# A change to a kernel

A Trainium2 kernel in raw Bass. Each change is traced through the code before it is run; then its result is given, and at the end why.

## The inputs

From the reference program:

~~~python
kernel_name = 'mk_xattn_ffn_d1_seqx_r8_4f8848'
~~~

The reference program's inputs, by name, type and shape:

~~~text
x: float32 [4, 256, 256]
ctx_1024: float32 [4, 256, 128]
L0_xattn_in_proj_w: float32 [256, 128]
L0_xattn_conv_w: float32 [256, 4]
L0_xattn_conv_b: float32 [256]
L0_xattn_x_proj_w: float32 [40, 256]
L0_xattn_dt_proj_w: float32 [256, 8]
L0_xattn_dt_proj_b: float32 [256]
L0_xattn_A_log: float32 [256, 16]
L0_xattn_D: float32 [256]
L0_ffn_sw1: float32 [2, 256, 176]
L0_ffn_sb1: float32 [2, 176]
L0_ffn_sw2: float32 [2, 176, 256]
L0_ffn_sb2: float32 [2, 256]
L0_ffn_rw1: float32 [32, 256, 176]
L0_ffn_rb1: float32 [32, 176]
L0_ffn_rw2: float32 [32, 176, 256]
L0_ffn_rb2: float32 [32, 256]
L0_ffn_router_w: float32 [256, 32]
L0_ffn_router_b: float32 [32]
~~~

## The kernel

This version passes the check below. Parts that the changes do not touch are left out, as marked.

~~~python
from contextlib import ExitStack
import concourse.bass as bass
from concourse import mybir
F32 = mybir.dt.float32
F32R = mybir.dt.float32r
BF16 = mybir.dt.bfloat16
ALU = mybir.AluOpType
ACT = mybir.ActivationFunctionType
AX = mybir.AxisListType
P = 128
B, L, DX = 4, 256, 256
DC_IN = 128
KD = DX // P
NS, DR, KC = 16, 8, 4
NR, NSH, HID, TOPK = 32, 2, 176, 6
NT_S = -(-NSH * HID // P)
NT_R = NR * HID // P
NT = NT_S + NT_R
PAIRS = [[0, 1], [2]] + [[t, t + 1] for t in range(NT_S, NT, 2)]
# ... lines 20 to 25 stand in the diff
LOWEST = -3.0e38
HUGE = 3.0e38
WCH = 4
NW = -(-NT // WCH)
PAR = {}
_at = 0
for _name, _n in (("win", DX), ("cw", KD * KC), ("cb", KD), ("xall", KD * NXA), ("dtw", DX), ("dtb", KD),
                  ("alog", KD * NS), ("dd", KD), ("rw", KD * NR), ("rb", NR), ("b1", NT), ("ident", P)):
    PAR[_name] = (_at, _at + _n)
# ... lines 35 to 44 stand in the diff
    for _k in range(KD):
        _u = 2 * _c + _k
        UNITS += [(("decay", _c, _k), max(_u - 1, 0)), (("bu", _c, _k), _u), (("scan", _c, _k), _u),
# ... lines 48 to 58 stand in the diff
    HEAD += [(("decay", _c, _k), 0) for _k in range(KD)] + [(("bu", _c, _k), 0) for _k in range(KD)]
    HEAD += [(n, 0) for n in ((), ("stats",), ("rs1", "nb1"), ("zz",), ("ez1",), ("ez2",), ("ez3",), ("zmul",))[_c]]
    HEAD += [(("scan", _c, _k), 0) for _k in range(KD)]
    HEAD += [(("C", _c), 0)] + [(("prod", _c, _k), 0) for _k in range(KD)] + [(("piece", _c), 0)]
# ... lines 63 to 74 stand in the diff
            return ctx.enter_context(nc.sbuf_tensor(name, shape, dt))
        def ps(name, shape, dt=F32):
# ... lines 77 to 84 stand in the diff
        w1l = sb("w1l", [P, NT, KD * P], F32R)
# ... lines 86 to 92 stand in the diff
        win, cb, dtb, dd, rb, b1, ident = (pv(n) for n in ("win", "cb", "dtb", "dd", "rb", "b1", "ident"))
        xall = pv("xall").rearrange("p (k m) -> p k m", k=KD)
        cw = pv("cw").rearrange("p (k m) -> p k m", k=KD)
# ... lines 96 to 102 stand in the diff
        st6 = sb("st6", [P, KD, 6])
        mv = sb("mv", [P, KD, 2])
        rs1 = sb("rs1", [P, KD])
        nb1 = sb("nb1", [P, KD])
        cv = sb("cv", [P, KD, L])
        e1 = sb("e1", [P, KD, L])
# ... lines 109 to 113 left out
        sz = sb("sz", [P, KD, L])
# ... lines 115 to 118 left out
        x1 = sb("x1", [P, 2, KD, L])
# ... lines 120 to 124 left out
        xh = sb("xh", [P, 2, KD, L], F32R)
        xl = sb("xl", [P, 2, KD, L], F32R)
        lg = sb("lg", [P, 2, NR + 2])
        m8 = sb("m8", [P, 2, 8])
        nm = sb("nm", [P, 2])
        sink = sb("sink", [P, 1])
        rep = sb("rep", [P, 2, NR + 2])
        ex = sb("ex", [P, 2, NR])
        mask = sb("mask", [P, 2, NR])
        em = sb("em", [P, 2, NR])
# ... lines 135 to 160 stand in the diff
                                                                                        "dve_router_step"))
        act_front_step, act_z_step = sem("act_front_step"), sem("act_z_step")
        aexp_done, aneg_done, const_done = sem("aexp_done"), sem("aneg_done"), sem("const_done")
# ... lines 164 to 172 stand in the diff
        def wait_w2(eng, b, p):
            eng.wait_ge(ld_w2[p % RING], b * (16 * NP // RING) + 16 * (p // RING + 1))
        class Steps:
            def __init__(self, eng, s, per):
                self.eng, self.s, self.n, self.per, self.base = eng, s, per, per, 0
            def start(self, b):
                assert self.n == self.per, self.n
                self.n, self.base = 0, b * self.per
            def did(self, ins):
                ins.then_inc(self.s, 1)
                self.n += 1
            def wait(self):
                self.eng.wait_ge(self.s, self.base + self.n)
            def then(self, ins):
                self.did(ins)
                self.wait()
        def run(eng, pair, step):
            def beside(b, p, this=True, later=True):
                return ([(n, b + 1) for n, at in THIS if this and at == p] +
                        [(n, b + 2) for n, at in NEXT if later and at == p])
            for name, b in HEAD:
                step(name, b)
            for p in range(SKEW):
                pair(0, p, OPEN[p])
            with eng.Fori(0, B - 2) as i:
                for p in range(SKEW, NP):
# ... lines 199 to 205 left out
            for p in range(SKEW, NP):
                pair(B - 1, p, [])
        def before(b, p, d):
            return (b, p - d) if p >= d else (b - 1, p - d + NP)
        def exists(b, p, d):
            return not (type(b) is int and b == 0 and p < d)
        def split(b, p):
            return p in SPLIT or (type(b) is int and b == B - 1)
        def nth_split(b, p):
            return b * len(SPLIT) + sum(split(b, q) for q in range(p + 1))
        def first(b):
            return type(b) is int and b == 0
        def products(b, c):
            return (pr, ya)[c % 2] if first(b) else (pr if c else ya)
        @block.sync
        def _(eng):
            eng.dma_start(par[:, 0:NPAR_EARLY], par_d[:, 0:NPAR_EARLY]).then_inc(ld_early, 16)
            eng.dma_start(ctxT[:, 0], ctx_d[:, 0]).then_inc(ld_early, 16)
            eng.dma_start(xr[:, 0], xr_d[:, 0]).then_inc(ld_xr, 16)
            eng.dma_start(par[:, NPAR_EARLY:], par_d[:, NPAR_EARLY:]).then_inc(ld_par, 16)
            eng.dma_start(small[:], small_d).then_inc(ld_par, 16)
            eng.dma_start(selbc[:], selbc_d).then_inc(ld_sel, 16)
            for b in range(2):
                eng.dma_start(x1[:, b], xT_d[:, :, b, :]).then_inc(ld_xT, 16)
            for i in range(NW):
                a, e = i * WCH, min(NT, (i + 1) * WCH)
# ... lines 232 to 267 stand in the diff
            return bb if type(b) is int and b < 2 else misc
        @block.tensor
        def _(pe):
            def sum_states(c):
                for k in range(KD):
                    for j in range(2):
                        if j == 0:
                            pe.wait_ge(S["prod_done"], c * KD + k + 1)
                        mm = pe.matmul(acc[:, k, :], ident, (pr, ya)[c % 2][:, k, j * L:(j + 1) * L],
                                       start=c + k + j == 0, stop=c == NC - 1 and j == 1, skip_group_check=True)
                mm.then_inc(S["y_added"], 1)
            def step(name, b):
                if name[0] == "B":
# ... lines 281 to 283 left out
                    else:
                        if first(b):
                            pe.wait_ge(ld_sel, 16)
                        pe.wait_ge(S["bcs_done"], b + 1)
                        pe.wait_ge(S["sp_done"], b + 1)
                    for j in range(2):
                        mm = pe.matmul(bb[:, j, :], selbc[:, 2 * c + j:2 * c + j + 1].broadcast_to([96, P]), bcs[:],
                                       start=True, stop=True)
                    mm.then_inc(S["b_ready"], 1)
                elif name[0] == "C":
# ... lines 294 to 296 left out
                    for j in range(2):
                        n = NS + 2 * c + j
                        mm = pe.matmul(cc[:, j, :], selbc[:, n:n + 1].broadcast_to([96, P]), bcs[:],
                                       start=True, stop=True)
                    mm.then_inc(S["c_ready"], 1)
                elif name[0] == "sum":
                    sum_states(name[1])
                elif name == "xin":
# ... lines 305 to 314 stand in the diff
                        pe.wait_ge(ld_par, 32)
                    pe.wait_ge(S["u_done"], b + 1)
                    for k in range(KD):
                        mm = pe.matmul(cc[0:NXA, 0, :], xall[:, k, :], u[:, k, :], start=k == 0, stop=k == KD - 1)
                    mm.then_inc(S["xall_done"], 1)
                elif name == "dt":
                    pe.wait_ge(S["dtl_done"], b + 1)
                    for k in range(KD):
                        mm = pe.matmul(bb[:, k, :], dtw[:, k * P:(k + 1) * P], dtl, start=True, stop=True)
# ... lines 324 to 330 stand in the diff
                    mm.then_inc(S["mean_done"], 1)
                elif name == "var":
                    pe.wait_ge(S["sq_done"], b + 1)
# ... lines 334 to 339 stand in the diff
                        for k in range(KD):
# ... lines 341 to 353 stand in the diff
                    pe.wait_ge(S["w2l_done"], nth_split(b, p))
                else:
                    pe.wait_ge(S["hg_done"], b * NP + p + 1)
                    wait_w2(pe, b, p)
                if p == 0:
                    pe.wait_ge(S["ot_done"], b + 1)
                for i, t in enumerate(PAIRS[p]):
                    for k in range(KD):
                        one = slice(k * P, (k + 1) * P)
# ... lines 363 to 369 stand in the diff
                                           skip_group_check=True)
                mm.then_inc(S["l2_done"], 1)
                if p == B2_AT:
                    for k in range(KD):
                        pe.matmul(acc[:, k, :], b2x[:, k * P:(k + 1) * P], gT[:], start=False, stop=False,
                                  skip_group_check=True)
# ... lines 376 to 402 stand in the diff
                if exists(b, p, SKEW):
                    second_layer(*before(b, p, SKEW))
                for name, at in beside:
                    if name in BEHIND:
                        step(name, at)
            run(pe, pair, step)
            for p in range(NP - SKEW, NP):
                second_layer(B - 1, p)
        @block.scalar
        def _(act):
            fr, zs = Steps(act, act_front_step, 3), Steps(act, act_z_step, 3)
            act.preload_act_table_set("natural_log_exp_and_others")
            todo = list(range(NW))
            def split_w1(n):
                for i in todo[:n]:
                    a, e = i * WCH, min(NT, (i + 1) * WCH)
                    act.wait_ge(ld_w1[i % 2], 16 * (i // 2 + 1))
                    act.activation(w1h[:, a:e, :].rearrange("p t m -> p (t m)"), stage[:, i % 2, 0:(e - a) * KD * P],
                                   ACT.Copy).then_inc(w1h_done, 1)
                del todo[:n]
            def step(name, b):
                if name == "cv0":
                    fr.start(b)
                    if first(b):
# ... lines 427 to 429 left out
                    act.wait_ge(S["xin_done"], b + 1)
                    for k in range(KD):
                        ins = act.activation(cv[:, k, :], xin(b)[:, k, :], ACT.Identity, scale=cw[:, k, KC - 1:KC],
                                             bias=cb[:, k:k + 1])
                    ins.then_inc(S["cv0_done"], 1)
                elif name == "econv":
                    act.wait_ge(S["conv_done"], b + 1)
                    act.activation(e1[:], cv[:], ACT.Exp, scale=-1.0).then_inc(S["econv_done"], 1)
                elif name == "usig":
                    if first(b):
                        act.wait_ge(ld_par, 32)
                        act.activation(aneg[:], pv("alog"), ACT.Exp).then_inc(aexp_done, 1)
                    act.wait_ge(S["uclip_done"], b + 1)
                    fr.then(act.activation(e1[:], e1[:], ACT.Ln))
                    act.activation(e1[:], e1[:], ACT.Exp, scale=-1.0).then_inc(S["usig_done"], 1)
                    if first(b):
                        split_w1(1)
                elif name == "dtl":
                    act.wait_ge(S["xall_done"], b + 1)
                    act.activation(dtl, cc[NBC:NXA, 0, :], ACT.Copy).then_inc(S["dtl_done"], 1)
                    if first(b):
                        split_w1(1)
                elif name == "sp":
                    act.wait_ge(S["dt_done"], b + 1)
                    for k in range(KD):
                        ins = act.activation(sp[:, k, :], bb[:, k, :], ACT.Abs, bias=dtb[:, k:k + 1])
                    fr.then(ins)
                    fr.did(act.activation(sp[:], sp[:], ACT.Exp, scale=-1.0))
                    for k in range(KD):
                        act.activation(v[:, k, :], bb[:, k, :], ACT.Relu, bias=dtb[:, k:k + 1])
                    fr.wait()
                    act.activation(sp[:], sp[:], ACT.Ln, bias=1.0).then_inc(S["sp_done"], 1)
                elif name[0] == "decay":
# ... lines 463 to 465 left out
                    else:
                        act.wait_ge(S["delta_done"], b + 1)
                        if first(b):
                            act.wait_ge(aneg_done, 1)
                    for j in range(2):
                        n = k * NS + 2 * c + j
                        ins = act.activation(dA[:, k, j * L + 1:(j + 1) * L], delta[:, k, 1:L], ACT.Exp,
                                             scale=aneg[:, n:n + 1])
                    ins.then_inc(S["da_ready"], 1)
# ... lines 475 to 478 left out
                elif name == "rs1":
                    zs.start(b)
                    act.wait_ge(S["aggr_done"], b + 1)
                    zs.then(act.activation(rs1[:], mv[:, :, 1], ACT.Ln, bias=epsc[:]))
                    act.activation(rs1[:], rs1[:], ACT.Exp, scale=-0.5).then_inc(S["rs1_done"], 1)
# ... lines 484 to 490 stand in the diff
                    act.wait_ge(S["zz_done"], b + 1)
                    act.wait_ge(S["u_done"], b + 1)
                    zs.did(act.activation(ez[:], sz[:], ACT.Exp, scale=-1.0))
                elif name == "ez2":
                    zs.wait()
                    zs.did(act.activation(ez[:], ez[:], ACT.Ln, bias=1.0))
                elif name == "ez3":
                    zs.wait()
                    act.activation(ez[:], ez[:], ACT.Exp, scale=-1.0).then_inc(S["ez_done"], 1)
                elif name == "r2":
                    act.wait_ge(S["var_done"], b + 1)
                    act.activation(r2, misc[:, 0, :], ACT.Ln, bias=epsc[:]).then_inc(S["lnvar_done"], 1)
                    act.wait_ge(S["lnvar_done"], b + 1)
                    act.activation(r2, r2, ACT.Exp, scale=-0.5).then_inc(S["r2_done"], 1)
# ... lines 505 to 510 stand in the diff
                        ins = act.activation(ex[:, t, :], lg[:, t, 0:NR], ACT.Exp, bias=nm[:, t:t + 1])
                    ins.then_inc(S["ex_done"], 1)
            def pair(b, p, beside):
                if first(b) and p < SKEW:
# ... lines 515 to 521 stand in the diff
                if split(b, p):
# ... lines 523 to 544 stand in the diff
            dve.memset(lg[:], LOWEST).then_inc(S["ot_done"], 1)
            dve.memset(g34[:], 1.0 / NSH).then_inc(S["stored"], 16)
            def step(name, b):
                if name == "taps":
                    fr.start(b)
                    if first(b):
                        dve.wait_ge(ld_early, 32)
                    dve.wait_ge(S["xin_done"], b + 1)
                    dve.wait_ge(S["cv0_done"], b + 1)
                    for s in range(1, KC):
                        if s > 1:
                            fr.wait()
                        for k in range(KD):
                            ins = dve.scalar_tensor_tensor(cv[:, k, s:], xin(b)[:, k, 0:L - s],
                                                           cw[:, k, KC - 1 - s:KC - s], cv[:, k, s:],
                                                           ALU.mult, ALU.add)
                            if s < KC - 1:
                                fr.did(ins)
                    ins.then_inc(S["conv_done"], 1)
                elif name == "uclip":
                    dve.wait_ge(S["econv_done"], b + 1)
                    dve.tensor_scalar(e1[:], e1[:], BIG, 1.0, ALU.min, ALU.add).then_inc(S["uclip_done"], 1)
# ... lines 567 to 573 stand in the diff
                    dve.tensor_tensor(u[:], cv[:], e1[:], ALU.mult).then_inc(S["u_done"], 1)
                elif name == "split":
                    dve.wait_ge(S["xall_done"], b + 1)
                    fr.then(dve.tensor_copy(bcs[:], cc[0:96, 0, :]))
                    fr.then(dve.tensor_tensor(bcr, cc[0:96, 0, :], bcs[:], ALU.subtract))
                    fr.then(dve.tensor_copy(bcm, bcr))
                    dve.tensor_copy(bcs[32:64, :], bcm[32:64, :])
                    dve.tensor_tensor(bcs[64:96, :], bcr[64:96, :], bcm[64:96, :],
                                      ALU.subtract).then_inc(S["bcs_done"], 1)
                elif name == "delta":
                    dve.wait_ge(S["sp_done"], b + 1)
                    fr.then(dve.tensor_tensor(delta[:], v[:], sp[:], ALU.add))
                    dve.tensor_tensor(du[:], delta[:], u[:], ALU.mult).then_inc(S["delta_done"], 1)
                elif name[0] == "bu":
# ... lines 588 to 593 left out
                    dve.tensor_tensor(bu[:, k, :].rearrange("p (j l) -> p j l", j=2), bb[:],
                                      du[:, k:k + 1, :].broadcast_to([P, 2, L]), ALU.mult).then_inc(S["bu_done"], 1)
                elif name[0] == "scan":
# ... lines 597 to 600 left out
                    dve.tensor_tensor_scan(bu[:, k, :], dA[:, k, :], bu[:, k, :], 0.0, ALU.mult,
                                           ALU.add).then_inc(S["scan_done"], 1)
                elif name[0] == "prod":
                    c, k = name[1:]
                    dve.wait_ge(S["c_ready"], b * NC + c + 1)
                    if c > 1:
                        if first(b):
                            dve.wait_ge(S["y_added"], c - 1)
                        else:
                            dve.wait_ge(S["y_folded"], ((b - 1) * NC + c - 2) * KD + k + 1)
                    dve.wait_ge(S["scan_done"], (b * NC + c) * KD + k + 1)
                    dve.tensor_tensor(products(b, c)[:, k, :], bu[:, k, :], cc[:].rearrange("p a b -> p (a b)"),
# ... lines 613 to 621 stand in the diff
                        ins = dve.bn_aggr(mv[:, k, :], st6[:, k, :])
                    ins.then_inc(S["aggr_done"], 1)
                elif name == "nb1":
                    dve.wait_ge(S["rs1_done"], b + 1)
                    dve.scalar_tensor_tensor(nb1[:], mv[:, :, 0], -1.0, rs1[:], ALU.mult,
                                             ALU.mult).then_inc(S["nb1_done"], 1)
                elif name == "zmul":
                    dve.wait_ge(S["ez_done"], b + 1)
                    dve.tensor_tensor(sz[:], sz[:], ez[:], ALU.mult).then_inc(S["zmul_done"], 1)
                elif name == "x1":
                    bk.start(b)
                    if first(b):
                        dve.wait_ge(S["y_added"], NC)
                    else:
                        dve.wait_ge(S["y_folded"], b * NC * KD)
                    dve.wait_ge(ld_xT, b * 16 + 16)
                    ysum = acc if first(b) else y
                    for k in range(KD):
                        bk.did(dve.scalar_tensor_tensor(y[:, k, :], u[:, k, :], dd[:, k:k + 1], ysum[:, k, :], ALU.mult,
                                                        ALU.add))
                    bk.wait()
                    dve.wait_ge(S["zmul_done"], b + 1)
                    bk.then(dve.tensor_tensor(y, y, sz[:], ALU.mult))
                    dve.tensor_tensor(x1[:, b % 2], y, x1[:, b % 2], ALU.add).then_inc(S["x1_done"], 1)
                elif name == "centre":
                    dve.wait_ge(S["mean_done"], b + 1)
                    bk.then(dve.tensor_tensor(xc, x1[:, b % 2], misc[:, 0:1, :].broadcast_to([P, KD, L]), ALU.subtract))
                    dve.tensor_tensor(sq, xc, xc, ALU.mult).then_inc(S["sq_done"], 1)
                elif name == "norm":
# ... lines 651 to 653 left out
                    bk.then(dve.tensor_scalar(n1, n2, -0.5, 1.5, ALU.mult, ALU.add))
                    bk.then(dve.tensor_tensor(n2, n1, r2, ALU.mult))
                    dve.tensor_tensor(xs, xc, n2.rearrange("p (o l) -> p o l", o=1).broadcast_to([P, KD, L]),
                                      ALU.mult).then_inc(S["xs_done"], 1)
                elif name == "xl":
                    dve.wait_ge(S["xh_done"], b + 1)
                    dve.tensor_tensor(xl[:, b % 2], xs, xh[:, b % 2].bitcast(F32), ALU.subtract).then_inc(S["xl_done"], 1)
                elif name == "top":
                    own.start(b)
                    dve.wait_ge(S["logits_done"], b + 1)
                    own.then(dve.tensor_tensor(lg[:, :, 0:NR], misc[:, :, 0:NR],
                                              rb.rearrange("p (o n) -> p o n", o=1).broadcast_to([P, 2, NR]), ALU.add))
                    dve.memset(sink[:], 0.0)
                    for t in range(2):
                        own.did(dve.max(m8[:, t, :], lg[:, t, 0:NR]))
                    own.wait()
                    dve.tensor_scalar(nm[:], m8[:, :, 0], -1.0, None, ALU.mult).then_inc(S["nm_done"], 1)
                elif name == "gates":
                    own.then(dve.memset(m8[:, :, TOPK:8], LOWEST))
                    dve.memset(sink[:], 0.0)
                    for t in range(2):
                        own.did(dve.match_replace(rep[:, t, :], m8[:, t, :], lg[:, t, :], HUGE))
                    own.wait()
                    own.then(dve.tensor_tensor(mask[:], rep[:, :, 0:NR], lg[:, :, 0:NR], ALU.not_equal))
                    dve.wait_ge(S["ex_done"], b + 1)
                    own.then(dve.tensor_tensor(em[:], ex[:], mask[:], ALU.mult))
# ... lines 680 to 697 stand in the diff
                if exists(b, p, 1) and split(*before(b, p, 1)):
                    lower_h(*before(b, p, 1))
                if p == SKEW - 1 and exists(b, p, SKEW):
                    final(*before(b, p, SKEW)[:1])
                for name, at in beside:
                    step(name, at)
# ... lines 704 to 710 stand in the diff
                dve.tensor_tensor(x1[:, b % 2], acc[:], x1[:, b % 2], ALU.add).then_inc(S["ot_done"], 1)
            run(dve, pair, step)
            lower_h(B - 1, NP - 1)
            final(B - 1)
        @block.gpsimd
        def _(pool):
            todo = list(range(NW))
            def split_w1(n):
                for i in todo[:n]:
                    a, e = i * WCH, min(NT, (i + 1) * WCH)
                    pool.wait_ge(w1h_done, i + 1)
                    pool.tensor_tensor(w1l[:, a:e, :].rearrange("p t m -> p (t m)"),
                                       stage[:, i % 2, 0:(e - a) * KD * P],
                                       w1h[:, a:e, :].rearrange("p t m -> p (t m)").bitcast(F32),
                                       ALU.subtract).then_inc(w1l_done, 1)
# ... lines 726 to 746 left out
            def pair(b, p, beside):
                for name, at in beside:
                    step(name, at)
                if split(b, p):
                    n = len(PAIRS[p])
                    pool.wait_ge(S["w2h_done"], nth_split(b, p))
                    pool.tensor_tensor(w2l[:, p % 4, 0:n, :], w2[:, p % RING, 0:n, :],
                                       w2h[:, p % 4, 0:n, :].bitcast(F32), ALU.subtract).then_inc(S["w2l_done"], 1)
            run(pool, pair, step)
def kernel(**inputs):
    import ml_dtypes
    import numpy as np
    import concourse.bacc as bacc
    from concourse.bass_utils import run_bass_kernel_spmd
    def get(n):
        return np.asarray(inputs[n])
    def halves(a):
        return a.reshape((KD, P) + a.shape[1:]).swapaxes(0, 1)
    x = get("x")
    xa = {k: get("L0_xattn_" + k) for k in ("in_proj_w", "conv_w", "conv_b", "x_proj_w", "dt_proj_w", "dt_proj_b",
                                            "A_log", "D")}
    ff = {k: get("L0_ffn_" + k) for k in ("sw1", "sb1", "sw2", "sb2", "rw1", "rb1", "rw2", "rb2", "router_w",
                                          "router_b")}
    f32 = x.dtype
# ... lines 771 to 783 stand in the diff
    par = np.zeros((P, NPAR), f32)
    def put(name, a):
        par[:, PAR[name][0]:PAR[name][1]] = a.reshape(P, -1)
    put("win", xa["in_proj_w"].T)
    put("xall", np.concatenate([xp[:, :, DR:]] * 3 + [xp[:, :, :DR]], axis=2))
# ... lines 789 to 793 left out
    put("dd", halves(xa["D"]))
    put("rw", halves(ff["router_w"]))
    put("rb", np.broadcast_to(ff["router_b"], (P, NR)))
    put("b1", b1.reshape(NT, P).T)
    put("ident", np.eye(P, dtype=f32))
# ... lines 799 to 806 stand in the diff
        "in_xr": halves(x.transpose(1, 0, 2)).swapaxes(1, 2),
        "in_ctx": get("ctx_1024").transpose(2, 0, 1),
        "in_par": par,
# ... lines 810 to 823 stand in the diff
~~~

## The check

Each version is built for the chip and then run in the instruction-level simulator with its race detector on. The run must end, and the outputs must be finite and agree with the reference within bounds. A version can fail by a data race, a semaphore race, a deadlock, NaN or inf, wrong values, a read of memory that it has not written, or a refusal by the build. The simulator fills memory that was never written with NaN and refuses most reads of bytes that still belong to an earlier tile.

## Change 1, to the kernel above

~~~diff
--- before.py
+++ after.py
@@ -20,6 +20,9 @@
 NP = len(PAIRS)
 NPR = NT_R // 2
 NC = NS // 2
+NSINGLE = NR // 2
+REM = HID - P
+NREM = NR * REM // P
 NBC = 3 * 2 * NS
 NXA = NBC + DR
 EPS = 1e-5
@@ -35,10 +38,13 @@
     _at += _n
 NPAR = _at
 NPAR_EARLY = PAR["cb"][1]
-TURN_AT = 1
+ZB = 4
+GRING = 4
 SKEW = 3
 RING = 6
 B2_AT = 4
+SINGLE0 = NP - NPR
+REMPARTS = 10
 UNITS = []
 for _c in range(NC):
     UNITS += [(("B", _c), 2 * _c), (("C", _c), 2 * _c + 1)]
@@ -48,11 +54,18 @@
                   (("prod", _c, _k), _u), (("fold", _c, _k), _u)]
 ZGATE = [("stats", 2), ("rs1", 3), ("nb1", 4), ("zz", 5), ("ez1", 6), ("ez2", 7), ("ez3", 8), ("zmul", 10)]
 BACK = [("yfold", 16), ("x1", 17), ("mean", 18), ("centre", 19), ("var", 20), ("r2", 20), ("norm", 20), ("logits", 21),
-        ("xh", 21), ("xl", 21), ("top", 21), ("ex", 22), ("gates", 22)]
+        ("xh", 21), ("xl", 21), ("top", 21), ("ex", 22), ("gates", 22), ("turn", 23)]
 THIS = UNITS + ZGATE + BACK
 NEXT = [("xin", 14), ("cv0", 15), ("taps", 16), ("econv", 17), ("uclip", 17), ("usig", 18), ("u", 19), ("xall", 20),
         ("dtl", 21), ("split", 21), ("dt", 21), ("sp", 22), ("delta", 23)]
-BEHIND = ("mean", "logits", "xall", "dt")
+BEHIND = ("mean", "logits", "xall", "dt", "turn")
+SEGMENTS = []
+for _e in range(NR):
+    _at = _e * REM
+    while _at < (_e + 1) * REM:
+        _to = min((_e + 1) * REM, (_at // P + 1) * P)
+        SEGMENTS.append((_e, _at // P, _at % P, _to - _at))
+        _at = _to
 HEAD = [(n, 0) for n in ("xin", "cv0", "taps", "econv", "uclip", "usig", "u", "xall", "dtl", "dt", "split", "sp", "delta")]
 for _c in range(NC):
     HEAD += [(("B", _c), 0)]
@@ -63,12 +76,12 @@
     HEAD += [(("sum", _c - 1), 0)] if _c else []
 HEAD += [("rest", 0), ("xin", 1), ("cv0", 1), (("sum", NC - 1), 0), ("x1", 0), ("taps", 1), ("mean", 0), ("centre", 0),
          ("econv", 1), ("uclip", 1), ("usig", 1), ("var", 0), ("r2", 0), ("norm", 0), ("u", 1), ("xh", 0), ("logits", 0),
-         ("xl", 0), ("top", 0), ("ex", 0), ("gates", 0)]
+         ("xl", 0), ("top", 0), ("ex", 0), ("gates", 0), ("turn", 0)]
 OPEN = [[("xall", 1), ("dtl", 1), ("split", 1)], [("dt", 1), ("sp", 1), ("delta", 1)],
         [(n, 1) for q in range(SKEW) for n, at in THIS if at == q]]
 SPLIT = []
 BIG = 2.0 ** 63
-def xattn_ffn_kernel(nc: bass.Bass, xT_d, xr_d, ctx_d, par_d, small_d, w1_d, w2_d, selg_d, selbc_d, out_d):
+def xattn_ffn_kernel(nc: bass.Bass, xT_d, xr_d, ctx_d, par_d, small_d, w1_d, w2_d, selbc_d, gates_d, out_d):
     ctx = ExitStack()
     with ctx:
         def sb(name, shape, dt=F32):
@@ -77,8 +90,8 @@
             return ctx.enter_context(nc.psum_tensor(name, shape, dt))
         def sem(name):
             return ctx.enter_context(nc.semaphore(name))
-        xr = sb("xr", [P, B, KD, DX])
-        ctxT = sb("ctxT", [P, B, L])
+        xr = sb("xr", [P, 2, KD, DX])
+        ctxT = sb("ctxT", [P, 2, L])
         par = sb("par", [P, NPAR])
         small = sb("small", [NR + NSH, DX])
         w1h = sb("w1h", [P, NT, KD * P], F32R)
@@ -86,7 +99,8 @@
         w2 = sb("w2", [P, RING, 2, DX])
         w2l = sb("w2l", [P, 4, 2, DX], F32R)
         w2h = sb("w2h", [P, 4, 2, DX], F32R)
-        selg = sb("selg", [3 * NR, NT_R, P], BF16)
+        gone = sb("gone", [P, GRING, 2, L])
+        grem = sb("grem", [P, NREM, L])
         selbc = sb("selbc", [3 * 2 * NS, 2 * NS], BF16)
         def pv(name):
             return par[:, PAR[name][0]:PAR[name][1]]
@@ -96,7 +110,6 @@
         rw = pv("rw").rearrange("p (k m) -> p k m", k=KD)
         dtw = pv("dtw")[NBC:NXA, :]
         b2x = small[:]
-        identb = sb("identb", [P, P], BF16)
         meanw = sb("meanw", [P, P])
         aneg = sb("aneg", [P, KD * NS])
         epsc = sb("epsc", [P, 1])
@@ -135,26 +148,22 @@
         sm = sb("sm", [P, 2])
         rsm = sb("rsm", [P, 2])
         g34 = sb("g34", [P, 2, NR + NSH])
-        gr = sb("gr", [P, 2, NR])
-        g3 = sb("g3", [P, 2, 3, NR], BF16)
-        gst = sb("gst", [3 * NR, L], BF16)
         gT = sb("gT", [NR + NSH, L])
         stage = sb("stage", [P, 2, WCH * KD * P])
         hg = stage[:].rearrange("p h (a b l) -> p (h a) b l", a=2, b=2)
-        hh = sb("hh", [P, 4, 2, L], F32R)
-        hl = sb("hl", [P, 4, 2, L], F32R)
-        z = [ps(f"z{i}", [P, 2, L]) for i in range(2)]
-        gb = [ps(f"gb{i}", [P, 2, L]) for i in range(2)]
+        hh = sb("hh", [P, SKEW, 2, L], F32R)
+        hl = sb("hl", [P, SKEW, 2, L], F32R)
+        z = [ps(f"z{i}", [P, 2, L]) for i in range(ZB)]
         acc = ps("acc", [P, KD, L])
         bb = ps("bb", [P, 2, L])
         cc = ps("cc", [P, 2, L])
         misc = ps("misc", [P, 2, L])
-        miscb = misc[:].rearrange("p a b -> p (a b)").bitcast(BF16)
         ld_early = sem("ld_early")
-        ld_ctx, ld_par, ld_xr, ld_xT, ld_sel, ld_selg = (sem(n) for n in
-                                                         ("ld_ctx", "ld_par", "ld_xr", "ld_xT", "ld_sel", "ld_selg"))
+        ld_ctx, ld_par, ld_xr, ld_xT, ld_sel, ld_rem = (sem(n) for n in
+                                                         ("ld_ctx", "ld_par", "ld_xr", "ld_xT", "ld_sel", "ld_rem"))
         ld_w1 = [sem(f"ld_w1_{i}") for i in range(2)]
         ld_w2 = [sem(f"ld_w2_{i}") for i in range(RING)]
+        ld_g = [sem(f"ld_g_{i}") for i in range(GRING)]
         w1h_done, w1l_done = sem("w1h_done"), sem("w1l_done")
         dve_front_step, dve_z_step, dve_back_step, dve_router_step = (sem(n) for n in ("dve_front_step", "dve_z_step",
                                                                                         "dve_back_step",
@@ -164,9 +173,9 @@
         names = ["xin_done", "conv_done", "econv_done", "u_done", "xall_done", "dtl_done", "bcs_done", "dt_done",
                  "v_done", "sp_done", "delta_done", "zz_done", "ez_done", "zmul_done", "b_ready", "c_ready", "bu_done", "da_ready",
                  "scan_done", "prod_done", "y_folded", "x1_done", "xs_done", "mean_done", "sq_done", "var_done", "r2_done",
-                 "xh_done", "xl_done", "logits_done", "nm_done", "ex_done", "g3_done", "turned", "gates_done",
-                 "z_ready", "relu_done", "hg_done", "ot_done", "stored", "lnvar_done", "aggr_done", "rs1_done", "nb1_done",
-                 "cv0_done", "y_added", "uclip_done", "usig_done", "gb_ready", "hh_done", "hl_done", "w2h_done", "w2l_done",
+                 "xh_done", "xl_done", "logits_done", "nm_done", "ex_done", "g34_done", "turned", "gates_done",
+                 "z_ready", "relu_done", "hg_done", "ot_done", "stored", "spilled", "lnvar_done", "aggr_done", "rs1_done", "nb1_done",
+                 "cv0_done", "y_added", "uclip_done", "usig_done", "hh_done", "hl_done", "w2h_done", "w2l_done",
                  "l2_done"]
         S = {n: sem(n) for n in names}
         block = ctx.enter_context(nc.Block())
@@ -232,36 +241,61 @@
                 if i >= 2:
                     eng.wait_ge(w1l_done, i - 1)
                 if i == 4:
-                    eng.dma_start(ctxT[:, 1:], ctx_d[:, 1:]).then_inc(ld_ctx, 16)
+                    eng.dma_start(ctxT[:, 1], ctx_d[:, 1]).then_inc(ld_ctx, 16)
                 eng.dma_start(stage[:, i % 2, 0:(e - a) * KD * P].rearrange("p (t m) -> p t m", m=KD * P),
                               w1_d[:, a:e, :]).then_inc(ld_w1[i % 2], 16)
-            eng.dma_start(selg[:], selg_d).then_inc(ld_selg, 16)
             def load_w2(p):
                 t, n = PAIRS[p][0], len(PAIRS[p])
                 eng.dma_start(w2[:, p % RING, 0:n, :], w2_d[:, t:t + n, :]).then_inc(ld_w2[p % RING], 16)
             for p in range(RING):
                 load_w2(p)
-            eng.dma_start(xr[:, 1:], xr_d[:, 1:]).then_inc(ld_xr, 16)
+            def load_xr(b):
+                eng.dma_start(xr[:, b % 2], xr_d[:, b]).then_inc(ld_xr, 16)
             def store(b):
                 eng.wait_ge(S["ot_done"], b + 2)
                 eng.dma_start(out_d[:, :, b, :], x1[:, b % 2]).then_inc(S["stored"], 16)
             def next_w2(b, p):
                 eng.wait_ge(S["l2_done"], b * NP + p + 1)
                 load_w2((p + RING) % NP)
-            def next_x(b):
-                eng.wait_ge(S["stored"], 16 * b + 16)
-                eng.dma_start(x1[:, (b + 1) % 2], xT_d[:, :, b + 1, :]).then_inc(ld_xT, 16)
-            for p in range(NP):
-                next_w2(0, p)
-            store(0)
-            with eng.Fori(1, B - 1) as i:
+            def gate_one(b, p):
+                e = 2 * (p - SINGLE0)
+                eng.dma_start(gone[:, p % GRING], gates_d[b % 2, e:e + 2, :].rearrange("(o e) l -> o e l", o=1).broadcast_to(
+                    [P, 2, L])).then_inc(ld_g[p % GRING], 16)
+            def gate_rem(b, part):
+                for e, t, at, n in SEGMENTS[part::REMPARTS]:
+                    eng.dma_start(grem[at:at + n, t, :], gates_d[b % 2, e:e + 1, :].broadcast_to([n, L])).then_inc(ld_rem, 16)
+            load_xr(1)
+            for b in range(B):
+                eng.wait_ge(S["gates_done"], b + 1)
+                eng.dma_start(gates_d[b % 2], gT[0:NR, :]).then_inc(S["spilled"], 16)
+                if b:
+                    eng.wait_ge(S["hg_done"], b * NP)
+                eng.wait_ge(S["spilled"], 16 * b + 16)
+                for p in range(SINGLE0, SINGLE0 + GRING):
+                    gate_one(b, p)
                 for p in range(NP):
-                    if p == 2:
-                        next_x(i)
-                    next_w2(i, p)
-                store(i)
-            for p in range(NP - RING):
-                next_w2(B - 1, p)
+                    if SINGLE0 <= p < SINGLE0 + NSINGLE - GRING:
+                        eng.wait_ge(S["hg_done"], b * NP + p + 1)
+                        gate_one(b, p + GRING)
+                    if 4 <= p < 4 + REMPARTS:
+                        gate_rem(b, p - 4)
+                    if p == SKEW and b:
+                        store(b - 1)
+                    if p == SKEW + 4 and 0 < b < B - 1:
+                        eng.wait_ge(S["stored"], 16 * b + 16)
+                        eng.dma_start(x1[:, (b + 1) % 2], xT_d[:, :, b + 1, :]).then_inc(ld_xT, 16)
+                    if p == 8 and b + 2 < B:
+                        eng.wait_ge(S["zz_done"], b + 1)
+                        load_xr(b + 2)
+                    if p == 6 and b == 0:
+                        eng.wait_ge(S["xin_done"], 2)
+                        for f in range(2, B):
+                            eng.dma_start(ctxT[:, f % 2], ctx_d[:, f]).then_inc(ld_ctx, 16)
+                    if p >= SKEW:
+                        if b < B - 1 or p - SKEW < NP - RING:
+                            next_w2(b, p - SKEW)
+                    elif b:
+                        next_w2(b - 1, p - SKEW + NP)
             store(B - 1)
             eng.wait_ge(S["stored"], 16 * (B + 1))
         def xin(b):
@@ -305,10 +339,10 @@
                     if first(b):
                         pe.wait_ge(ld_early, 32)
                     else:
-                        pe.wait_ge(ld_ctx, 16)
+                        pe.wait_ge(ld_ctx, 16 * b)
                         pe.wait_ge(S["bu_done"], NC * KD)
                     for k in range(KD):
-                        mm = pe.matmul(xin(b)[:, k, :], win[:, k * P:(k + 1) * P], ctxT[:, b, :], start=True, stop=True)
+                        mm = pe.matmul(xin(b)[:, k, :], win[:, k * P:(k + 1) * P], ctxT[:, b % 2, :], start=True, stop=True)
                     mm.then_inc(S["xin_done"], 1)
                 elif name == "xall":
                     if first(b):
@@ -324,7 +358,7 @@
                     mm.then_inc(S["dt_done"], 1)
                 elif name == "mean":
                     if first(b):
-                        pe.wait_ge(const_done, 4)
+                        pe.wait_ge(const_done, 3)
                     pe.wait_ge(S["x1_done"], b + 1)
                     for k in range(KD):
                         mm = pe.matmul(misc[:, 0, :], meanw[:], x1[:, b % 2, k, :], start=k == 0, stop=k == KD - 1)
@@ -334,6 +368,11 @@
                     for k in range(KD):
                         mm = pe.matmul(misc[:, 0, :], meanw[:], sq[:, k, :], start=k == 0, stop=k == KD - 1)
                     mm.then_inc(S["var_done"], 1)
+                elif name == "turn":
+                    pe.wait_ge(S["g34_done"], b + 1)
+                    for t in range(2):
+                        mm = pe.matmul(misc[0:NR + NSH, 1, t * P:(t + 1) * P], g34[:, t, :], ident, start=True, stop=True)
+                    mm.then_inc(S["turned"], 1)
                 elif name == "logits":
                     pe.wait_ge(S["xs_done"], b + 1)
                     for t in range(2):
@@ -341,13 +380,6 @@
                             mm = pe.matmul(misc[:, t, 0:NR], xs[:, k, t * P:(t + 1) * P], rw[:, k, :],
                                            start=k == 0, stop=k == KD - 1)
                     mm.then_inc(S["logits_done"], 1)
-            def turn(b):
-                pe.wait_ge(S["g3_done"], b + 1)
-                for t in range(2):
-                    pe.transpose(miscb[0:3 * NR, t * P:(t + 1) * P], g3[:, t].rearrange("p a b -> p (a b)"), identb[:])
-                for t in range(2):
-                    mm = pe.transpose(misc[0:NR + NSH, 1, t * P:(t + 1) * P], g34[:, t, :], ident)
-                mm.then_inc(S["turned"], 1)
             def second_layer(b, p):
                 if split(b, p):
                     pe.wait_ge(S["hl_done"], nth_split(b, p))
@@ -363,7 +395,8 @@
                         parts = [(w2[:, p % RING, i, one], hg[:, p % 4, i, :])]
                         if split(b, p):
                             lo, hi = w2l[:, p % 4, i, one], w2h[:, p % 4, i, one]
-                            parts = [(lo, hh[:, p % 4, i, :]), (hi, hl[:, p % 4, i, :]), (hi, hh[:, p % 4, i, :])]
+                            parts = [(lo, hh[:, p % SKEW, i, :]), (hi, hl[:, p % SKEW, i, :]),
+                                     (hi, hh[:, p % SKEW, i, :])]
                         for n, (weights, h) in enumerate(parts):
                             last = p == NP - 1 and i + 1 == len(PAIRS[p]) and n + 1 == len(parts)
                             mm = pe.matmul(acc[:, k, :], weights, h, start=t + k + n == 0, stop=last,
@@ -376,27 +409,18 @@
             def pair(b, p, beside):
                 if p == 0:
                     pe.wait_ge(S["xl_done"], b + 1)
-                if exists(b, p, 2):
-                    pe.wait_ge(S["hg_done"], b * NP + p - 1)
+                if exists(b, p, ZB - 1):
+                    pe.wait_ge(S["relu_done"], b * NP + p - ZB + 2)
                 for i, t in enumerate(PAIRS[p]):
                     if t % WCH == 0:
                         pe.wait_ge(w1l_done, t // WCH + 1)
                     for k in range(KD):
                         one = slice(k * P, (k + 1) * P)
                         xh_, xl_ = xh[:, b % 2, k, :], xl[:, b % 2, k, :]
-                        pe.matmul(z[p % 2][:, i, :], w1l[:, t, one], xh_, start=k == 0, stop=False)
-                        pe.matmul(z[p % 2][:, i, :], w1h[:, t, one], xl_, start=False, stop=False)
-                        mm = pe.matmul(z[p % 2][:, i, :], w1h[:, t, one], xh_, start=False, stop=k == KD - 1)
+                        pe.matmul(z[p % ZB][:, i, :], w1l[:, t, one], xh_, start=k == 0, stop=False)
+                        pe.matmul(z[p % ZB][:, i, :], w1h[:, t, one], xl_, start=False, stop=False)
+                        mm = pe.matmul(z[p % ZB][:, i, :], w1h[:, t, one], xh_, start=False, stop=k == KD - 1)
                 mm.then_inc(S["z_ready"], 1)
-                if PAIRS[p][0] >= NT_S:
-                    if PAIRS[p][0] == NT_S:
-                        pe.wait_ge(ld_selg, 16)
-                        pe.wait_ge(S["gates_done"], b + 1)
-                    for i, t in enumerate(PAIRS[p]):
-                        mm = pe.matmul(gb[p % 2][:, i, :], selg[:, t - NT_S, :], gst[:], start=True, stop=True)
-                    mm.then_inc(S["gb_ready"], 1)
-                if p == TURN_AT:
-                    turn(b)
                 for name, at in beside:
                     if name not in BEHIND:
                         step(name, at)
@@ -484,7 +508,7 @@
                 elif name == "zz":
                     act.wait_ge(S["nb1_done"], b + 1)
                     for k in range(KD):
-                        ins = act.activation(sz[:, k, :], xr[:, b, k, :], ACT.Identity, scale=rs1[:, k:k + 1],
+                        ins = act.activation(sz[:, k, :], xr[:, b % 2, k, :], ACT.Identity, scale=rs1[:, k:k + 1],
                                              bias=nb1[:, k:k + 1])
                     ins.then_inc(S["zz_done"], 1)
                 elif name == "ez1":
@@ -505,6 +529,9 @@
                 elif name == "xh":
                     act.wait_ge(S["xs_done"], b + 1)
                     act.activation(xh[:, b % 2], xs, ACT.Copy).then_inc(S["xh_done"], 1)
+                elif name == "turn":
+                    act.wait_ge(S["turned"], b + 1)
+                    act.activation(gT[:], misc[0:NR + NSH, 1, :], ACT.Copy).then_inc(S["gates_done"], 1)
                 elif name == "ex":
                     act.wait_ge(S["nm_done"], b + 1)
                     for t in range(2):
@@ -515,7 +542,7 @@
                     act.wait_ge(w1l_done, NW)
                 act.wait_ge(S["z_ready"], b * NP + p + 1)
                 for i, t in enumerate(PAIRS[p]):
-                    ins = act.activation(hg[:, p % 4, i, :], z[p % 2][:, i, :], ACT.Relu, bias=b1[:, t:t + 1])
+                    ins = act.activation(hg[:, p % 4, i, :], z[p % ZB][:, i, :], ACT.Relu, bias=b1[:, t:t + 1])
                 ins.then_inc(S["relu_done"], 1)
                 if exists(b, p, 1) and split(*before(b, p, 1)):
                     upper_h(*before(b, p, 1))
@@ -523,22 +550,18 @@
                     n = len(PAIRS[p])
                     wait_w2(act, b, p)
                     act.activation(w2h[:, p % 4, 0:n, :], w2[:, p % RING, 0:n, :], ACT.Copy).then_inc(S["w2h_done"], 1)
-                if p == TURN_AT:
-                    act.wait_ge(S["turned"], b + 1)
-                    act.activation(gst[:], miscb[0:3 * NR, 0:L], ACT.Copy)
-                    act.activation(gT[:], misc[0:NR + NSH, 1, :], ACT.Copy).then_inc(S["gates_done"], 1)
                 for name, at in beside:
                     step(name, at)
             def upper_h(b, p):
                 n = len(PAIRS[p])
                 act.wait_ge(S["hg_done"], b * NP + p + 1)
-                act.activation(hh[:, p % 4, 0:n], hg[:, p % 4, 0:n], ACT.Copy).then_inc(S["hh_done"], 1)
+                act.activation(hh[:, p % SKEW, 0:n], hg[:, p % 4, 0:n], ACT.Copy).then_inc(S["hh_done"], 1)
             run(act, pair, step)
             upper_h(B - 1, NP - 1)
         @block.vector
         def _(dve):
             fr, zs = Steps(dve, dve_front_step, 8), Steps(dve, dve_z_step, 2)
-            bk, own = Steps(dve, dve_back_step, 8), Steps(dve, dve_router_step, 15)
+            bk, own = Steps(dve, dve_back_step, 8), Steps(dve, dve_router_step, 10)
             dve.memset(epsc[:], EPS).then_inc(const_done, 1)
             dve.memset(meanw[:], 1.0 / DX).then_inc(const_done, 1)
             dve.memset(dA[:].rearrange("p k (j l) -> p (k j) l", j=2)[:, :, 0:1], 0.0).then_inc(const_done, 1)
@@ -567,7 +590,6 @@
                 elif name == "u":
                     if first(b):
                         dve.wait_ge(ld_par, 32)
-                        dve.tensor_copy(identb[:], ident).then_inc(const_done, 1)
                         dve.wait_ge(aexp_done, 1)
                         dve.tensor_scalar(aneg[:], aneg[:], -1.0, None, ALU.mult).then_inc(aneg_done, 1)
                     dve.wait_ge(S["usig_done"], b + 1)
@@ -613,9 +635,9 @@
                                       ALU.mult).then_inc(S["prod_done"], 1)
                 elif name == "stats":
                     zs.start(b)
-                    dve.wait_ge(ld_xr, 16 if first(b) else 32)
-                    for k in range(KD):
-                        zs.did(dve.bn_stats(st6[:, k, :], xr[:, b, k, :]))
+                    dve.wait_ge(ld_xr, 16 * (b + 1))
+                    for k in range(KD):
+                        zs.did(dve.bn_stats(st6[:, k, :], xr[:, b % 2, k, :]))
                     zs.wait()
                     dve.memset(sink[:], 0.0)
                     for k in range(KD):
@@ -680,18 +702,18 @@
                     own.then(dve.tensor_reduce(sm[:], em[:], AX.X, ALU.add))
                     own.then(dve.reciprocal(rsm[:], sm[:]))
                     for t in range(2):
-                        own.did(dve.tensor_scalar(g34[:, t, 0:NR], em[:, t, :], rsm[:, t:t + 1], None, ALU.mult))
-                    own.wait()
-                    own.then(dve.tensor_copy(g3[:, :, 0, :], g34[:, :, 0:NR]))
-                    own.then(dve.tensor_tensor(gr[:], g34[:, :, 0:NR], g3[:, :, 0, :], ALU.subtract))
-                    own.then(dve.tensor_copy(g3[:, :, 1, :], gr[:]))
-                    dve.tensor_tensor(g3[:, :, 2, :], gr[:], g3[:, :, 1, :], ALU.subtract).then_inc(S["g3_done"], 1)
+                        ins = dve.tensor_scalar(g34[:, t, 0:NR], em[:, t, :], rsm[:, t:t + 1], None, ALU.mult)
+                    ins.then_inc(S["g34_done"], 1)
             def pair(b, p, beside):
                 dve.wait_ge(S["relu_done"], b * NP + p + 1)
                 n = len(PAIRS[p])
-                if PAIRS[p][0] >= NT_S:
-                    dve.wait_ge(S["gb_ready"], b * NPR + p - (NP - NPR) + 1)
-                    ins = dve.tensor_tensor(hg[:, p % 4], hg[:, p % 4], gb[p % 2][:], ALU.mult)
+                if p >= SINGLE0 + NSINGLE:
+                    r = 2 * (p - SINGLE0 - NSINGLE)
+                    dve.wait_ge(ld_rem, (b + 1) * 16 * len(SEGMENTS))
+                    ins = dve.tensor_tensor(hg[:, p % 4], hg[:, p % 4], grem[:, r:r + 2, :], ALU.mult)
+                elif p >= SINGLE0:
+                    dve.wait_ge(ld_g[p % GRING], b * (16 * NSINGLE // GRING) + 16 * ((p - SINGLE0) // GRING + 1))
+                    ins = dve.tensor_tensor(hg[:, p % 4], hg[:, p % 4], gone[:, p % GRING], ALU.mult)
                 else:
                     ins = dve.tensor_scalar(hg[:, p % 4, 0:n], hg[:, p % 4, 0:n], 1.0 / NSH, None, ALU.mult)
                 ins.then_inc(S["hg_done"], 1)
@@ -704,7 +726,7 @@
             def lower_h(b, p):
                 n = len(PAIRS[p])
                 dve.wait_ge(S["hh_done"], nth_split(b, p))
-                dve.tensor_tensor(hl[:, p % 4, 0:n], hg[:, p % 4, 0:n], hh[:, p % 4, 0:n].bitcast(F32),
+                dve.tensor_tensor(hl[:, p % SKEW, 0:n], hg[:, p % 4, 0:n], hh[:, p % SKEW, 0:n].bitcast(F32),
                                   ALU.subtract).then_inc(S["hl_done"], 1)
             def final(b):
                 dve.wait_ge(S["l2_done"], b * NP + NP)
@@ -771,13 +793,15 @@
     ns, off = NSH * HID, NT_S * P
     w1 = np.zeros((DX, NT * P), f32)
     w1[:, :ns] = ff["sw1"].transpose(1, 0, 2).reshape(DX, -1)
-    w1[:, off:] = ff["rw1"].transpose(1, 0, 2).reshape(DX, -1)
+    order = np.arange(NR * HID).reshape(NR, HID)
+    order = np.concatenate([order[:, :P].ravel(), order[:, P:].ravel()])
+    w1[:, off:] = ff["rw1"].transpose(1, 0, 2).reshape(DX, -1)[:, order]
     w2 = np.zeros((NT * P, DX), f32)
     w2[:ns] = ff["sw2"].reshape(-1, DX)
-    w2[off:] = ff["rw2"].reshape(-1, DX)
+    w2[off:] = ff["rw2"].reshape(-1, DX)[order]
     b1 = np.zeros((NT * P,), f32)
     b1[:ns] = ff["sb1"].reshape(-1)
-    b1[off:] = ff["rb1"].reshape(-1)
+    b1[off:] = ff["rb1"].reshape(-1)[order]
     w1 = w1.reshape(KD, P, NT, P).transpose(1, 2, 0, 3).reshape(P, NT, KD * P)
     w2 = w2.reshape(NT, P, DX).transpose(1, 0, 2)
     xp = halves(xa["x_proj_w"].T)
@@ -799,8 +823,6 @@
     small = np.zeros((NR + NSH, DX), f32)
     small[:NR] = ff["rb2"]
     small[NR:] = ff["sb2"]
-    expert = np.arange(NR * HID) // HID
-    selg = np.tile((expert[None, :] == np.arange(NR)[:, None]), (3, 1)).astype(ml_dtypes.bfloat16)
     selbc = np.tile(np.eye(2 * NS), (3, 1)).astype(ml_dtypes.bfloat16)
     arrays = {
         "in_xT": halves(x.transpose(2, 0, 1)),
@@ -810,14 +832,14 @@
         "in_small": small,
         "in_w1": w1,
         "in_w2": w2,
-        "in_selg": selg.reshape(3 * NR, NT_R, P),
         "in_selbc": selbc,
     }
     arrays = {k: np.ascontiguousarray(a) for k, a in arrays.items()}
     nc = bacc.Bacc("TRN2", target_bir_lowering=False, num_devices=1, dynamic_dma_scratch_size=1024)
     args = [nc.dram_tensor(k, a.shape, mybir.dt.from_np(a.dtype), kind="ExternalInput").ap() for k, a in arrays.items()]
     out = nc.dram_tensor("out_0", (P, KD, B, L), F32, kind="ExternalOutput").ap()
-    xattn_ffn_kernel(nc, *args, out)
+    gates = nc.dram_tensor("gates", (2, NR, L), F32).ap()
+    xattn_ffn_kernel(nc, *args, gates, out)
     r = run_bass_kernel_spmd(nc, [arrays], core_ids=[0])
     o = r.results[0]["out_0"]
     return np.ascontiguousarray(o.transpose(2, 3, 1, 0).reshape(B, L, DX))
~~~

### Trace

1. The diff, in order.
- Constants: `NSINGLE`, `REM`, `NREM`, `ZB`, `GRING`, `SINGLE0`, `REMPARTS`, `SEGMENTS`; `TURN_AT` goes and a `turn` step joins `BACK`, `BEHIND` and `HEAD`.
- Buffers: `xr` and `ctxT` get two slots; `selg`, `identb`, `gr`, `g3`, `gst`, `gb` go; `gone`, `grem` arrive; `hh`/`hl` shrink from 4 slots to `SKEW`; `z` grows to 4 banks.
- Semaphores: `ld_rem`, `ld_g`, `spilled`, `g34_done` arrive; `ld_selg`, `gb_ready`, `g3_done` go.
- Sync: gates spill to DRAM and come back broadcast; a new unrolled loop over `b`.
- PE: `ld_ctx` target, `const_done` 3, `turn` as matmul, `relu_done` guard, no `gates_done` wait.
- ACT: `turn` copy, `hh` index. DVE: router count 10, multiplies from `gone`/`grem`, `hl` index.
- Host: hidden units reordered; `gates` DRAM tensor.

2. Geometry. NT_S=3, NT_R=44, NT=47, NP=24, NPR=22, SINGLE0=2. Singles are p=2..17 (32 tiles, one expert each, `e = 2*(p-2)`); remainders are p=18..23 (12 tiles), r=0,2,..,10. `order` puts each expert's first 128 units first, then the 48-unit rests, for w1, w2 and b1 alike. At p=17, e=30,31. The layout agrees.

3. Space. SBUF bytes per partition removed: 4096+2048+11264+256+256+384+512+4096=22912; added 8192+12288=20480. It shrinks. PSUM: 4 z banks + acc, bb, cc, misc = 8 banks, full but legal.

4. Does the gate ring race? Slot p%4 is refilled for p+4 after `hg_done` reaches b*24+p+1, which the multiply reading `gone` increments. Each slot loads 4 times per b: 64, matching `16 * NSINGLE // GRING`. For p=14, the target is b*64+16*4. For b>0 the first four loads follow `wait_ge(S["hg_done"], b * NP)`. Closed.

5. `grem`: 32 segments of 48, split at 128 and 256 of every 384, give 40 segments, four in each of ten parts (p=4..13). The wait is the full (b+1)*640, so mixed increments cannot satisfy it early. Overwrites follow `hg_done` b*24. Closed.

6. Removed `gates_done` wait: who orders the `gT` read at `B2_AT`? `second_layer(b,4)` waits for hg of p=4, whose multiply waited on `ld_g`, issued after `spilled`, after `gates_done`. The next `gT` write waits for `turned(b+1)`, behind `g34_done(b+1)` from DVE at p=22, past b's `ld_g` waits, so the spill read is over too. DRAM half b%2 is rewritten only after DVE consumed the loads two batches earlier. Closed.

7. `turn`: g34 [128,34] as stationary, ident [128,128] as moving, output 34x128 in misc half 1. DVE has read the logits before g34 exists. ACT's read ends before PE's xin at (b+1,14), through gates_done and earlier hg waits. Router steps: top 1+2, gates 1+2+1+1+1+1 = 10. `const_done` has three printed memset increments; hidden waiters are not visible.

8. `z` ring: PE waits `relu_done` b*24+p-2, so pair p-3 is read; slot p%4 needs only p-4. For p=0, b=1 it needs 22 against 21. Enough.

9. `xr`: load 2 goes out at b=0, p=8 after `zz_done` 1; stats(1) ran at (0,2), before hg of p=8, so load 1 had landed. `ctxT` loads f=2 and f=3 are issued together on `ld_ctx` and xin(2) waits 32 of 48. The Trainium skill's page "DMA: Bandwidth & Descriptors" warns that two in-flight DMAs on one semaphore can fill each other's count. Could it be the failure? The unchanged start has the same form: two x1 loads on `ld_xT`, then a wait of 16, and that code passes this check. As a first finding of the simulator it is weak.

10. Sync progress. At p the wait is for hg(p); in the last batch ACT needs w2 of p-1, requested by `next_w2` at sync step p-4. The store at p=3 needs final(b-1), done by DVE at p=2. `stored` ends at 16*5. No cycle.

11. `hh`/`hl` with three slots, live only for b=3, where `split` is true. Is slot p%3 free when p+3 is written? `upper_h(p+3)` runs in ACT's pair p+4, after z_ready for p+4. PE's `second_layer(p)` sits in PE's pair p+3, before those z matmuls. The PSUM and TensorE pages of the Trainium skill state that matmuls complete in program order, so p=0..19 are ordered.

12. The last trip differs. `upper_h(B - 1, NP - 1)` stands after `run`, with no pair 24. It waits only `wait_ge(S["hg_done"], b * NP + p + 1)` = 96 and writes `hh[:, 23 % 3]`, slot 2. The previous occupant of slot 2 is p=20, read by `second_layer(3,20)` in PE's pair 23, after `mm.then_inc(S["z_ready"], 1)` reaches 96. The path to the write is z_ready 96, relu, relu_done 96, multiply, hg_done 96. None of it includes `l2_done` of p=20.

13. Is there another link? ACT's `wait_w2` for p=23 uses ring slot 5, whose load follows `l2_done` of p=17. `ld_rem` completed earlier. DVE's lower_h(22) follows the multiply and waits only for `hh_done`. Beside lists of the last batch are empty. So the ACT write to hh slot 2 and PE's reads of it are unordered. DVE's `lower_h(3,23)` writes hl slot 2 with only `hh_done` beyond that, so it has the same fault. With four slots p=23 displaced p=19, read in PE's pair 22 before z_ready 96; three slots lose exactly that margin.

14. Weighing. Geometry, counts, spills and sync progress close. The missing edge in steps 12 and 13 is structural: whatever the timing, nothing orders PE's reads of hh/hl for p=20 against the writes for p=23. The shared `ld_ctx` count is earlier but has a passing twin. The forecast is a data race on `hh` (and `hl`) at the tail of the last batch.

Verdict before the run: it fails with a data race (chance of passing: 14 in 100).

### Result

The version failed with a data race.

~~~text
RaceCondition: Single-core race (core 0)
WRITE(hh) without proper synchronization with prior op READ(hh) which is PE instruction #1882, but this WRITE is only synchronized with PE instructions through #1876.
Prior Instruction I-2536 :  PE Matmult out=[dt.float32@acc_set+256:[[512, 128], [1, 256]]] in=[dt.float32r@hh_set+1024:[[1536, 128], [1, 256]], dt.float32r@w2h_set+128:[[2048, 128], [1, 128]]] start_tensor_calc=False stop_tensor_calc=False tile_size=(128, 128) tile_position=(0, 0) 
Current Instruction I-3364 : ACT Activation wait:S[hg_done]>=96 out=[dt.float32r@hh_set+1024:[[1536, 128], [1, 512]]] in=[dt.float32@stage_set+1536:[[2048, 128], [1, 512]], 0, 1, 0] func=ActivationFunctionType.Copy  update:S[hh_done]++1
~~~

## Trying a fix

Steps 12 and 13 found it. The ACT write waits `S[hg_done]>=96` at `hh_set+1024`, slot 2. The PE read there uses `w2h_set+128`, p=20's slot 0, k=1: #1882, the sixth matmul after #1876. A wait on `l2_done` supplies the edge; `hh_done` carries it to `hl`.

~~~diff
--- before.py
+++ after.py
@@ -556,4 +556,5 @@
                 n = len(PAIRS[p])
                 act.wait_ge(S["hg_done"], b * NP + p + 1)
+                act.wait_ge(S["l2_done"], b * NP + p - SKEW + 1)
                 act.activation(hh[:, p % SKEW, 0:n], hg[:, p % 4, 0:n], ACT.Copy).then_inc(S["hh_done"], 1)
             run(act, pair, step)
~~~

For p=23 the wait is `l2_done` 93, raised by the last matmul of `second_layer(3, 20)`, so every read of slot 2 precedes both writes. Earlier trips wait for a second layer that PE issues before the z matmuls ACT has already seen, so no cycle appears. No buffer or increment count changes. The remaining risk is a fault later in the tail or in the values, which the first stop hid; it looks small. Chance of passing: 88 in 100.

The patched version passed the check.

The run confirms that the wait for `l2_done` closes the race on `hh`. Its extension to `hl` through `hh_done` rests on the code and on the clean run, and the patched version was not run on a chip. The patch cures the fault. Before the tail its waits add no new order; at the tail it gives up only the overlap that was the race. A single wait before `upper_h(B - 1, NP - 1)` would also serve.

## Why change 1 failed

A slot last read on another engine may be rewritten only when a wait, or a chain of waits, orders the write after that read. Inside the pair loop that edge came with the next pair's z_ready, and the call after `run` has no next pair. With four slots p=23 displaced p=19, read in pair 22 before z_ready 96. On a chip engines order only through semaphores, by the Trainium skill's architecture page, so PE could read p=23's values; no run on a chip shows whether it does.

The trace in hindsight. Steps 12 and 13 decided it; step 11 rightly limited the ordered range to p=0..19. The recounts hold: 22912 bytes removed against 20480 added, 40 segments, 10 router steps, `stored` 80. Step 7's count of `const_done` covers printed lines only, as it says. The `ld_ctx` count of step 9 is also in the patched version: that pass settles that the check accepts it.

To carry over. When a ring of buffers shrinks, recheck the calls after the pipelined loop: the wait that covered a slot's last reader inside the loop may come from a later iteration that the tail does not have.
